# Transposing x on the TensorEngine instead of loading it twice, splitting the normalised h into two buffers, one of which shares SBUF with the adjacency split parts

A Trainium2 kernel in raw Bass, reviewed for correctness before it was run.

## The reference

~~~python
import numpy as np
import jax
import jax.numpy as jnp
def _softmax(x, axis=-1):
    return jax.nn.softmax(x, axis=axis)
def _gelu(x):
    return jax.nn.gelu(x, approximate=True)
def _silu(x):
    return jax.nn.silu(x)
def _sigmoid(x):
    return jax.nn.sigmoid(x)
def _layernorm(x, axis=-1, eps=1e-05):
    m = jnp.mean(x, axis=axis, keepdims=True)
    v = jnp.var(x, axis=axis, keepdims=True)
    return (x - m) / jnp.sqrt(v + eps)
def _scatter_add(tgt, idx, src, axis=0):
    return tgt.at[idx].add(src)
def _segment_sum(src, seg, n):
    return jax.ops.segment_sum(src, seg, n)
kernel_name = 'mk_adj_preln_d1_adj_r2_ef0f2d'
def setup_inputs(seed: int=0):
    np.random.seed(seed)
    _w = jnp.asarray
    def _rec_inputs():
        import jax
        import jax.numpy as jnp
        _gk = jax.random.key(seed)
        x = -0.0005207 + 1.001 * jax.random.normal(jax.random.fold_in(_gk, 1), (8192, 128), jnp.float32)
        _w = (1.0 + jnp.arange(8192, dtype=jnp.float32)) ** (-0.5)
        _w = _w / _w.mean()
        _pij = jnp.clip(0.000244141 * _w[:, None] * _w[None, :], 0.0, 1.0)
        _a = jax.random.uniform(jax.random.fold_in(_gk, 2), (8192, 8192)) < _pij
        _a = jnp.logical_or(_a, jnp.eye(8192, dtype=bool))
        _af = _a.astype(jnp.float32)
        _af = _af * jax.random.uniform(jax.random.fold_in(_gk, 3), (8192, 8192), jnp.float32, 0.05, 1)
        adj = _af
        return (x, adj)
    x, adj = _rec_inputs()
    def _L0_gnn_setup():
        import jax, jax.numpy as jnp
        import numpy as np
        ALPHA = 0.1
        N, F = (8192, 128)
        key = jax.random.key(seed)
        k1, k2, k3 = jax.random.split(key, 3)
        x = jax.random.normal(k1, (N, F), dtype=jnp.float32)
        adj = jax.random.uniform(k2, (N, N), dtype=jnp.float32)
        h = jax.random.normal(k3, (N, F), dtype=jnp.float32)
        return {'x': x, 'adj': adj, 'h': h}
    _L0_gnn_all = _L0_gnn_setup()
    _L0_gnn_in = {k: v for k, v in _L0_gnn_all.items() if k in ('h',)}
    del _L0_gnn_all
    return {'x': x, 'adj': adj, 'L0_gnn_h': _L0_gnn_in['h']}
def reference(x, adj, L0_gnn_h):
    import jax
    import jax.numpy as jnp
    def _L0_gnn_ref(x, adj, h):
        import jax, jax.numpy as jnp
        import numpy as np
        ALPHA = 0.1
        N, F = (8192, 128)
        return (1.0 - ALPHA) * (adj @ x) + ALPHA * h
    h = jnp.maximum(_layernorm(x, axis=-1), 0.0)
    x = x + _L0_gnn_ref(h, adj, L0_gnn_h)
    return x
_drawn_inputs = setup_inputs
def setup_inputs(seed=0):
    import zlib
    import numpy as np
    out = dict(_drawn_inputs(seed))
    spreads = {}
    factors = {}
    for name, (base, spread) in spreads.items():
        noise = np.random.default_rng([zlib.crc32(name.encode()), seed]).standard_normal(out[name].shape)
        drawn = base * np.exp(spread * noise) if base else spread * noise
        out[name] = jnp.asarray(drawn.astype(out[name].dtype))
    for name, factor in factors.items():
        out[name] = (out[name] * factor).astype(out[name].dtype)
    return out
~~~

## The kernel before

This version passed the check below.

~~~python
from contextlib import ExitStack
import concourse.bass as bass
from concourse import mybir
F32 = mybir.dt.float32
F32R = mybir.dt.float32r
ALU = mybir.AluOpType
ACT = mybir.ActivationFunctionType
ALPHA = 0.1
EPS = 1e-05
P = 128
BM = 512
TILES_U = 4
SPLIT = (3, 2)
TILES_G = TILES_U * len(SPLIT)
SPLIT_G = sum(SPLIT)
FIRST = 10
LAST = 14
RING = 8
SLOTS = 2
HALF = 4096.0
BELOW = 1.0 - 2.0 ** -13
def gnn_layer(nc, x_rows, adj_t, x_t, h_t, out_t):
    F = x_rows.shape[2]
    KT = x_rows.shape[1]
    BLOCKS, UNITS = adj_t.shape[0], adj_t.shape[1]
    GROUPS = KT // TILES_G
    LAPS = UNITS // RING
    assert F == P and UNITS * TILES_U == KT and UNITS % RING == 0 and UNITS % len(SPLIT) == 0
    NSPLIT = [SPLIT[u % len(SPLIT)] for u in range(UNITS)]
    PART0 = [sum(NSPLIT[:u]) for u in range(UNITS)]
    assert FIRST % SLOTS == 0
    def split_units(i, u):
        return i * UNITS + (u - FIRST)
    with ExitStack() as ctx:
        def sb(name, shape, dt=F32):
            return ctx.enter_context(nc.sbuf_tensor(name, shape, dt))
        def sem(name):
            return ctx.enter_context(nc.semaphore(name))
        h_sb = sb("h_sb", [P, KT, F])
        h1_sb = sb("h1_sb", [P, sum(NSPLIT), F], F32R)
        h2_sb = sb("h2_sb", [P, sum(NSPLIT), F], F32R)
        e_sb = sb("e_sb", [P, sum(NSPLIT), F], F32R)
        adj_sb = sb("adj_sb", [P, RING, TILES_U, BM])
        a1_sb = sb("a1_sb", [P, SLOTS, max(SPLIT), BM], F32R)
        a2_sb = sb("a2_sb", [P, SLOTS, max(SPLIT), BM], F32R)
        d_sb = sb("d_sb", [P, SLOTS, max(SPLIT), BM], F32R)
        xt_sb = sb("xt_sb", [P, BM])
        ht_sb = sb("ht_sb", [P, BM])
        small_sb = sb("small_sb", [P, BM])
        out_sb = sb("out_sb", [P, BM])
        stats = sb("stats", [P, TILES_G, 6])
        mean2 = sb("mean2", [P, TILES_G])
        shift = sb("shift", [P, TILES_G])
        gap = sb("gap", [P, TILES_G])
        gap2 = sb("gap2", [P, TILES_G])
        spread = sb("spread", [P, TILES_G])
        within = sb("within", [P, TILES_G])
        var = sb("var", [P, TILES_G])
        std = sb("std", [P, TILES_G])
        rough = sb("rough", [P, TILES_G])
        square = sb("square", [P, TILES_G])
        error = sb("error", [P, TILES_G])
        rstd = sb("rstd", [P, TILES_G])
        large = ctx.enter_context(nc.psum_tensor("large", [P, BM], F32))
        small = ctx.enter_context(nc.psum_tensor("small", [P, BM], F32))
        x_loaded = sem("x_loaded")
        adj_loaded = [sem(f"adj_loaded{j}") for j in range(RING)]
        base_loaded = sem("base_loaded")
        unit_used = sem("unit_used")
        ln_step = sem("ln_step")
        var_ready = sem("var_ready")
        std_ready = sem("std_ready")
        rstd_ready = sem("rstd_ready")
        scale_ready = sem("scale_ready")
        h_ready = sem("h_ready")
        h1_ready = sem("h1_ready")
        e_ready = sem("e_ready")
        h_split = sem("h_split")
        a1_ready = sem("a1_ready")
        a2_ready = sem("a2_ready")
        d_ready = sem("d_ready")
        a1_free = sem("a1_free")
        parts_free = sem("parts_free")
        small_ready = sem("small_ready")
        small_copied = sem("small_copied")
        large_copied = sem("large_copied")
        base_summed = sem("base_summed")
        partly_summed = sem("partly_summed")
        out_ready = sem("out_ready")
        stored = sem("stored")
        block = ctx.enter_context(nc.Block())
        @block.sync
        def _(sp):
            def load_x(g):
                sp.dma_start(h_sb[:, g * TILES_G:(g + 1) * TILES_G, :],
                             x_rows[:, g * TILES_G:(g + 1) * TILES_G, :]).then_inc(x_loaded, 16)
            def load_unit(i, u):
                sp.dma_start(adj_sb[:, u % RING, :, :], adj_t[i, u]).then_inc(adj_loaded[u % RING], 16)
            def load_base(i):
                sp.dma_start(xt_sb[:, :], x_t[i]).then_inc(base_loaded, 16)
                sp.dma_start(ht_sb[:, :], h_t[i]).then_inc(base_loaded, 16)
            load_x(0)
            for u in range(UNITS):
                if u >= RING:
                    sp.wait_ge(unit_used, u - RING + 1)
                load_unit(0, u)
                if u + 1 < GROUPS:
                    sp.wait_ge(x_loaded, 16 * (u + 1))
                    load_x(u + 1)
            load_base(0)
            with sp.Fori(1, BLOCKS) as i:
                for u in range(UNITS):
                    sp.wait_ge(unit_used, i * UNITS + (u - RING + 1))
                    load_unit(i, u)
                    if u == RING + 4:
                        sp.wait_ge(out_ready, i)
                        load_base(i)
        @block.tensor
        def _(pe):
            def split_products(i, u, first, last):
                s, n, count = u % SLOTS, NSPLIT[u], split_units(i, u) + 1
                if first and not isinstance(i, int):
                    pe.wait_ge(small_copied, i)
                pe.wait_ge(a1_ready, count)
                for k in range(n):
                    nc.tensor.matmul(small[:, :], h1_sb[:, PART0[u] + k, :], a1_sb[:, s, k, :],
                                     start=(first and k == 0), stop=False)
                pe.wait_ge(a2_ready, count)
                for k in range(n):
                    mm = nc.tensor.matmul(small[:, :], h2_sb[:, PART0[u] + k, :], a2_sb[:, s, k, :],
                                          start=False, stop=(last and k == n - 1))
                if last:
                    mm.then_inc(small_ready, 1)
                if first and not isinstance(i, int):
                    pe.wait_ge(large_copied, i)
                pe.wait_ge(d_ready, count)
                for k in range(n):
                    mm = nc.tensor.matmul(large[:, :], e_sb[:, PART0[u] + k, :], d_sb[:, s, k, :],
                                          start=(u == 0 and k == 0), stop=False)
                    if k == 0:
                        mm.then_inc(a1_free, 1)
                mm.then_inc(parts_free, 1)
            def plain_products(i, u, k0):
                pe.wait_ge(adj_loaded[u % RING], i * (16 * LAPS) + 16 * (u // RING + 1))
                for k in range(k0, TILES_U):
                    mm = nc.tensor.matmul(large[:, :], h_sb[:, u * TILES_U + k, :], adj_sb[:, u % RING, k, :],
                                          start=(u == 0 and k == 0), stop=(u == UNITS - 1 and k == TILES_U - 1))
                mm.then_inc(unit_used, 1)
            for u in range(UNITS):
                if u % len(SPLIT) == 0:
                    pe.wait_ge(h_ready, u // len(SPLIT) + 1)
                if u >= FIRST:
                    if u % len(SPLIT) == 0 or u == FIRST:
                        pe.wait_ge(h_split, u // len(SPLIT) + 1)
                    split_products(0, u, u == FIRST, u == UNITS - 1)
                plain_products(0, u, NSPLIT[u] if u >= FIRST else 0)
            with pe.Fori(1, BLOCKS - 1) as i:
                for u in range(UNITS):
                    split_products(i, u, u == 0, u == UNITS - 1)
                    plain_products(i, u, NSPLIT[u])
            pe.wait_ge(small_copied, BLOCKS - 1)
            pe.wait_ge(large_copied, BLOCKS - 1)
            for u in range(UNITS):
                if u < LAST:
                    split_products(BLOCKS - 1, u, u == 0, u == LAST - 1)
                plain_products(BLOCKS - 1, u, NSPLIT[u] if u < LAST else 0)
        @block.scalar
        def _(act):
            def deviation(g):
                act.wait_ge(var_ready, g + 1)
                nc.scalar.activation(std[:, :], var[:, :], ACT.Sqrt).then_inc(std_ready, 1)
            def normalise(g):
                act.wait_ge(scale_ready, g + 1)
                for k in range(TILES_G):
                    tile = h_sb[:, bass.ds(g * TILES_G + k, 1), :]
                    last = nc.scalar.activation(tile, tile, ACT.Relu, scale=rstd[:, k:k + 1],
                                                bias=shift[:, k:k + 1])
                last.then_inc(h_ready, 1)
            def leading_h(g):
                act.wait_ge(h_ready, g + 1)
                for j, n in enumerate(SPLIT):
                    last = nc.scalar.activation(h1_sb[:, bass.ds(g * SPLIT_G + sum(SPLIT[:j]), n), :],
                                                h_sb[:, bass.ds(g * TILES_G + j * TILES_U, n), :],
                                                ACT.Copy, scale=BELOW / HALF)
                last.then_inc(h1_ready, 1)
            def scale_e(g):
                act.wait_ge(e_ready, g + 1)
                part = e_sb[:, bass.ds(g * SPLIT_G, SPLIT_G), :]
                nc.scalar.activation(part, part.bitcast(F32), ACT.Copy, scale=HALF).then_inc(h_split, 1)
            deviation(0)
            normalise(0)
            with act.Fori(1, GROUPS) as g:
                deviation(g)
                leading_h(g - 1)
                normalise(g)
                scale_e(g - 1)
            leading_h(GROUPS - 1)
            scale_e(GROUPS - 1)
            def copy_small(i):
                act.wait_ge(small_ready, i)
                nc.scalar.activation(small_sb[:, :], small[:, :], ACT.Copy,
                                     scale=(1.0 - ALPHA) * (HALF + 1.0)).then_inc(small_copied, 1)
            def copy_large(i):
                act.wait_ge(unit_used, i * UNITS)
                nc.scalar.activation(out_sb[:, :], large[:, :], ACT.Copy,
                                     scale=1.0 - ALPHA).then_inc(large_copied, 1)
            def store(i):
                act.wait_ge(out_ready, i)
                act.dma_start(out_t[i - 1], out_sb[:, :]).then_inc(stored, 16)
            def leading_part(i, u):
                s, n = u % SLOTS, NSPLIT[u]
                act.wait_ge(adj_loaded[u % RING], i * (16 * LAPS) + 16 * (u // RING + 1))
                act.wait_ge(a1_free, split_units(i, u) + 1)
                nc.scalar.activation(a1_sb[:, s, 0:n, :], adj_sb[:, u % RING, 0:n, :],
                                     ACT.Copy, scale=BELOW).then_inc(a1_ready, 1)
            def rest(i, u):
                if u == 0:
                    copy_small(i)
                if u == 1:
                    copy_large(i)
                if u == 8:
                    store(i)
                if u == UNITS - 1:
                    act.wait_ge(stored, i * 16)
            for u in range(FIRST, UNITS):
                leading_part(0, u)
            with act.Fori(1, BLOCKS - 1) as i:
                for u in range(UNITS):
                    leading_part(i, u)
                    rest(i, u)
            for u in range(UNITS):
                if u < LAST:
                    leading_part(BLOCKS - 1, u)
                rest(BLOCKS - 1, u)
            copy_small(BLOCKS)
            copy_large(BLOCKS)
            store(BLOCKS)
            act.wait_ge(stored, 16 * BLOCKS)
        @block.vector
        def _(dve):
            dve.sem_inc(a1_free, SLOTS)
            dve.sem_inc(parts_free, SLOTS)
            def normalisation(g):
                STEPS = 6
                dve.wait_ge(x_loaded, g * 16 + 16)
                for k in range(TILES_G):
                    last = nc.vector.bn_stats(stats[:, k, :], h_sb[:, bass.ds(g * TILES_G + k, 1), :])
                last.then_inc(ln_step, 1)
                dve.wait_ge(ln_step, g * STEPS + 1)
                nc.vector.tensor_tensor(gap[:, :], stats[:, :, 1], stats[:, :, 4], ALU.subtract)
                nc.vector.tensor_tensor(spread[:, :], stats[:, :, 2], stats[:, :, 5], ALU.add)
                nc.vector.tensor_tensor(mean2[:, :], stats[:, :, 1], stats[:, :, 4],
                                        ALU.add).then_inc(ln_step, 1)
                dve.wait_ge(ln_step, g * STEPS + 2)
                nc.vector.tensor_scalar(within[:, :], spread[:, :], 1.0 / F, EPS, ALU.mult, ALU.add)
                nc.vector.scalar_tensor_tensor(gap2[:, :], gap[:, :], 0.25, gap[:, :],
                                               ALU.mult, ALU.mult).then_inc(ln_step, 1)
                dve.wait_ge(ln_step, g * STEPS + 3)
                nc.vector.tensor_tensor(var[:, :], within[:, :], gap2[:, :], ALU.add).then_inc(var_ready, 1)
                dve.wait_ge(std_ready, g + 1)
                nc.vector.reciprocal(rough[:, :], std[:, :]).then_inc(ln_step, 1)
                dve.wait_ge(ln_step, g * STEPS + 4)
                nc.vector.tensor_tensor(square[:, :], rough[:, :], rough[:, :], ALU.mult).then_inc(ln_step, 1)
                dve.wait_ge(ln_step, g * STEPS + 5)
                nc.vector.scalar_tensor_tensor(error[:, :], square[:, :], -0.5, var[:, :],
                                               ALU.mult, ALU.mult).then_inc(ln_step, 1)
                dve.wait_ge(ln_step, g * STEPS + 6)
                if not isinstance(g, int):
                    dve.wait_ge(h_ready, g)
                nc.vector.scalar_tensor_tensor(rstd[:, :], error[:, :], 1.5, rough[:, :],
                                               ALU.add, ALU.mult).then_inc(rstd_ready, 1)
                dve.wait_ge(rstd_ready, g + 1)
                nc.vector.scalar_tensor_tensor(shift[:, :], mean2[:, :], -0.5, rstd[:, :],
                                               ALU.mult, ALU.mult).then_inc(scale_ready, 1)
            def trailing_h(g):
                dve.wait_ge(h1_ready, g + 1)
                for j, n in enumerate(SPLIT):
                    part = bass.ds(g * SPLIT_G + sum(SPLIT[:j]), n)
                    h = h_sb[:, bass.ds(g * TILES_G + j * TILES_U, n), :]
                    h1 = h1_sb[:, part, :].bitcast(F32)
                    nc.vector.scalar_tensor_tensor(h2_sb[:, part, :], h1, -HALF, h, ALU.mult, ALU.add)
                    last = nc.vector.scalar_tensor_tensor(e_sb[:, part, :], h1, -(HALF + 1.0), h,
                                                          ALU.mult, ALU.add)
                last.then_inc(e_ready, 1)
            normalisation(0)
            with dve.Fori(1, GROUPS) as g:
                normalisation(g)
                trailing_h(g - 1)
            trailing_h(GROUPS - 1)
            def base(i):
                dve.wait_ge(base_loaded, i * 32 + 32)
                nc.vector.scalar_tensor_tensor(xt_sb[:, :], ht_sb[:, :], ALPHA, xt_sb[:, :],
                                               ALU.mult, ALU.add).then_inc(base_summed, 1)
            def finish(i):
                dve.wait_ge(base_summed, i)
                dve.wait_ge(small_copied, i)
                nc.vector.tensor_tensor(xt_sb[:, :], xt_sb[:, :], small_sb[:, :],
                                        ALU.add).then_inc(partly_summed, 1)
                dve.wait_ge(partly_summed, i)
                dve.wait_ge(large_copied, i)
                nc.vector.tensor_tensor(out_sb[:, :], out_sb[:, :], xt_sb[:, :],
                                        ALU.add).then_inc(out_ready, 1)
            def trailing_parts(i, u):
                s, n, count = u % SLOTS, NSPLIT[u], split_units(i, u) + 1
                a = adj_sb[:, u % RING, 0:n, :]
                a1 = a1_sb[:, s, 0:n, :].bitcast(F32)
                dve.wait_ge(a1_ready, count)
                dve.wait_ge(parts_free, count)
                nc.vector.tensor_tensor(a2_sb[:, s, 0:n, :], a, a1, ALU.subtract).then_inc(a2_ready, 1)
                nc.vector.scalar_tensor_tensor(d_sb[:, s, 0:n, :], a1, 1.0 + 1.0 / HALF, a,
                                               ALU.mult, ALU.subtract).then_inc(d_ready, 1)
            for u in range(FIRST, UNITS):
                trailing_parts(0, u)
            base(0)
            with dve.Fori(1, BLOCKS - 1) as i:
                for u in range(UNITS):
                    trailing_parts(i, u)
                    if u == 2:
                        finish(i)
                    if u == 12:
                        base(i)
            for u in range(LAST):
                trailing_parts(BLOCKS - 1, u)
                if u == 2:
                    finish(BLOCKS - 1)
                if u == 12:
                    base(BLOCKS - 1)
            finish(BLOCKS)
def kernel(x, adj, L0_gnn_h):
    import numpy as np
    import concourse.bacc as bacc
    from concourse.bass_utils import run_bass_kernel_spmd
    x, adj, h = (np.asarray(a) for a in (x, adj, L0_gnn_h))
    N, F = x.shape
    blocks, units = N // BM, N // (P * TILES_U)
    def transposed_blocks(a):
        return np.ascontiguousarray(a.reshape(blocks, BM, F).transpose(0, 2, 1))
    arrays = {
        "x_rows": np.ascontiguousarray(x.reshape(N // P, P, F).transpose(1, 0, 2)),
        "adj_t": np.ascontiguousarray(adj.reshape(blocks, BM, units, TILES_U, P).transpose(0, 2, 4, 3, 1)),
        "x_t": transposed_blocks(x),
        "h_t": transposed_blocks(h),
    }
    nc = bacc.Bacc("TRN2", target_bir_lowering=False, num_devices=1)
    args = [nc.dram_tensor(name, a.shape, F32, kind="ExternalInput").ap() for name, a in arrays.items()]
    out = nc.dram_tensor("out_t", (blocks, F, BM), F32, kind="ExternalOutput").ap()
    gnn_layer(nc, *args, out)
    r = run_bass_kernel_spmd(nc, [arrays], core_ids=[0])
    return np.ascontiguousarray(r.results[0]["out_t"].transpose(0, 2, 1).reshape(N, F))
~~~

## The change

The change loads x only once, in transposed form. That copy feeds the residual sum directly and is turned by TensorEngine transposes into a double-buffered PSUM area, from which the layer norm reads. The normalised h is kept as `plain_h`, used in fp32 throughout, and `early_h`, used in fp32 until its split form `h1_sb`/`h2_sb`/`e_sb` takes over. To make room, `early_h` lies under the buffers for the split adjacency parts, the split starts at unit 12, and the DMA scratch is reduced.

~~~diff
--- before.py
+++ after.py
@@ -12,21 +12,21 @@
 TILES_U = 4
 SPLIT = (3, 2)
 TILES_G = TILES_U * len(SPLIT)
 SPLIT_G = sum(SPLIT)
-FIRST = 10
+FIRST = 12
 LAST = 14
 RING = 8
 SLOTS = 2
 HALF = 4096.0
 BELOW = 1.0 - 2.0 ** -13
-def gnn_layer(nc, x_rows, adj_t, x_t, h_t, out_t):
-    F = x_rows.shape[2]
-    KT = x_rows.shape[1]
+def gnn_layer(nc, adj_t, x_t, h_t, out_t):
+    GROUPS, F = x_t.shape[0], x_t.shape[1]
     BLOCKS, UNITS = adj_t.shape[0], adj_t.shape[1]
-    GROUPS = KT // TILES_G
+    KT = GROUPS * TILES_G
+    BT = BM // P
     LAPS = UNITS // RING
-    assert F == P and UNITS * TILES_U == KT and UNITS % RING == 0 and UNITS % len(SPLIT) == 0
+    assert F == P and UNITS * TILES_U == KT and BLOCKS * BT == KT and UNITS % RING == 0 and UNITS % len(SPLIT) == 0
     NSPLIT = [SPLIT[u % len(SPLIT)] for u in range(UNITS)]
     PART0 = [sum(NSPLIT[:u]) for u in range(UNITS)]
     assert FIRST % SLOTS == 0
     def split_units(i, u):
@@ -35,18 +35,21 @@
         def sb(name, shape, dt=F32):
             return ctx.enter_context(nc.sbuf_tensor(name, shape, dt))
         def sem(name):
             return ctx.enter_context(nc.semaphore(name))
-        h_sb = sb("h_sb", [P, KT, F])
+        x_sb = sb("x_sb", [P, KT, P])
+        plain_h = sb("plain_h", [P, KT - sum(NSPLIT), F])
         h1_sb = sb("h1_sb", [P, sum(NSPLIT), F], F32R)
         h2_sb = sb("h2_sb", [P, sum(NSPLIT), F], F32R)
         e_sb = sb("e_sb", [P, sum(NSPLIT), F], F32R)
         adj_sb = sb("adj_sb", [P, RING, TILES_U, BM])
+        with nc.sbuf_tensor("early_h", [P, sum(NSPLIT), F], F32) as early_h:
+            pass
         a1_sb = sb("a1_sb", [P, SLOTS, max(SPLIT), BM], F32R)
         a2_sb = sb("a2_sb", [P, SLOTS, max(SPLIT), BM], F32R)
         d_sb = sb("d_sb", [P, SLOTS, max(SPLIT), BM], F32R)
-        xt_sb = sb("xt_sb", [P, BM])
-        ht_sb = sb("ht_sb", [P, BM])
+        base_sb = sb("base_sb", [P, BM])
+        identity = sb("identity", [P, P])
         small_sb = sb("small_sb", [P, BM])
         out_sb = sb("out_sb", [P, BM])
         stats = sb("stats", [P, TILES_G, 6])
         mean2 = sb("mean2", [P, TILES_G])
@@ -62,10 +65,14 @@
         error = sb("error", [P, TILES_G])
         rstd = sb("rstd", [P, TILES_G])
         large = ctx.enter_context(nc.psum_tensor("large", [P, BM], F32))
         small = ctx.enter_context(nc.psum_tensor("small", [P, BM], F32))
+        rows = ctx.enter_context(nc.psum_tensor("rows", [P, 2 * TILES_G, F], F32))
         x_loaded = sem("x_loaded")
         adj_loaded = [sem(f"adj_loaded{j}") for j in range(RING)]
+        rows_ready = sem("rows_ready")
+        cleared = sem("cleared")
+        identity_ready = sem("identity_ready")
         base_loaded = sem("base_loaded")
         unit_used = sem("unit_used")
         ln_step = sem("ln_step")
         var_ready = sem("var_ready")
@@ -91,15 +98,13 @@
         block = ctx.enter_context(nc.Block())
         @block.sync
         def _(sp):
             def load_x(g):
-                sp.dma_start(h_sb[:, g * TILES_G:(g + 1) * TILES_G, :],
-                             x_rows[:, g * TILES_G:(g + 1) * TILES_G, :]).then_inc(x_loaded, 16)
+                sp.dma_start(x_sb[:, g * TILES_G:(g + 1) * TILES_G, :], x_t[g]).then_inc(x_loaded, 16)
             def load_unit(i, u):
                 sp.dma_start(adj_sb[:, u % RING, :, :], adj_t[i, u]).then_inc(adj_loaded[u % RING], 16)
             def load_base(i):
-                sp.dma_start(xt_sb[:, :], x_t[i]).then_inc(base_loaded, 16)
-                sp.dma_start(ht_sb[:, :], h_t[i]).then_inc(base_loaded, 16)
+                sp.dma_start(base_sb[:, :], h_t[i]).then_inc(base_loaded, 16)
             load_x(0)
             for u in range(UNITS):
                 if u >= RING:
                     sp.wait_ge(unit_used, u - RING + 1)
@@ -114,10 +119,28 @@
                     load_unit(i, u)
                     if u == RING + 4:
                         sp.wait_ge(out_ready, i)
                         load_base(i)
+        @block.gpsimd
+        def _(pool):
+            nc.gpsimd.memset(identity[:, :], 0.0).then_inc(cleared, 1)
+            pool.wait_ge(cleared, 1)
+            nc.gpsimd.affine_select(out=identity[:, :], in_=identity[:, :], compare_op=ALU.not_equal, fill=1.0,
+                                    base=0, pattern=[[-1, P]], channel_multiplier=1).then_inc(identity_ready, 1)
         @block.tensor
         def _(pe):
+            def turn(g):
+                pe.wait_ge(x_loaded, 16 * (g + 1))
+                if g >= 2:
+                    pe.wait_ge(h_ready, g - 1)
+                for k in range(TILES_G):
+                    mm = nc.tensor.transpose(rows[:, g % 2 * TILES_G + k, :], x_sb[:, g * TILES_G + k, :],
+                                             identity[:, :])
+                mm.then_inc(rows_ready, 1)
+            def stationary(u, k):
+                if k >= NSPLIT[u]:
+                    return plain_h[:, u * TILES_U - PART0[u] + k - NSPLIT[u], :]
+                return early_h[:, PART0[u] + k, :]
             def split_products(i, u, first, last):
                 s, n, count = u % SLOTS, NSPLIT[u], split_units(i, u) + 1
                 if first and not isinstance(i, int):
                     pe.wait_ge(small_copied, i)
@@ -142,12 +165,17 @@
                 mm.then_inc(parts_free, 1)
             def plain_products(i, u, k0):
                 pe.wait_ge(adj_loaded[u % RING], i * (16 * LAPS) + 16 * (u // RING + 1))
                 for k in range(k0, TILES_U):
-                    mm = nc.tensor.matmul(large[:, :], h_sb[:, u * TILES_U + k, :], adj_sb[:, u % RING, k, :],
+                    mm = nc.tensor.matmul(large[:, :], stationary(u, k), adj_sb[:, u % RING, k, :],
                                           start=(u == 0 and k == 0), stop=(u == UNITS - 1 and k == TILES_U - 1))
                 mm.then_inc(unit_used, 1)
+            pe.wait_ge(identity_ready, 1)
+            turn(0)
+            turn(1)
             for u in range(UNITS):
+                if 2 <= u < GROUPS:
+                    turn(u)
                 if u % len(SPLIT) == 0:
                     pe.wait_ge(h_ready, u // len(SPLIT) + 1)
                 if u >= FIRST:
                     if u % len(SPLIT) == 0 or u == FIRST:
@@ -171,19 +199,22 @@
                 nc.scalar.activation(std[:, :], var[:, :], ACT.Sqrt).then_inc(std_ready, 1)
             def normalise(g):
                 act.wait_ge(scale_ready, g + 1)
                 for k in range(TILES_G):
-                    tile = h_sb[:, bass.ds(g * TILES_G + k, 1), :]
-                    last = nc.scalar.activation(tile, tile, ACT.Relu, scale=rstd[:, k:k + 1],
-                                                bias=shift[:, k:k + 1])
+                    j, t = k // TILES_U, k % TILES_U
+                    if t < SPLIT[j]:
+                        tile = early_h[:, bass.ds(g * SPLIT_G + sum(SPLIT[:j]) + t, 1), :]
+                    else:
+                        at = j * TILES_U - sum(SPLIT[:j + 1]) + t
+                        tile = plain_h[:, bass.ds(g * (TILES_G - SPLIT_G) + at, 1), :]
+                    last = nc.scalar.activation(tile, rows[:, bass.ds(g % 2 * TILES_G + k, 1), :], ACT.Relu,
+                                                scale=rstd[:, k:k + 1], bias=shift[:, k:k + 1])
                 last.then_inc(h_ready, 1)
             def leading_h(g):
                 act.wait_ge(h_ready, g + 1)
-                for j, n in enumerate(SPLIT):
-                    last = nc.scalar.activation(h1_sb[:, bass.ds(g * SPLIT_G + sum(SPLIT[:j]), n), :],
-                                                h_sb[:, bass.ds(g * TILES_G + j * TILES_U, n), :],
-                                                ACT.Copy, scale=BELOW / HALF)
-                last.then_inc(h1_ready, 1)
+                part = bass.ds(g * SPLIT_G, SPLIT_G)
+                nc.scalar.activation(h1_sb[:, part, :], early_h[:, part, :], ACT.Copy,
+                                     scale=BELOW / HALF).then_inc(h1_ready, 1)
             def scale_e(g):
                 act.wait_ge(e_ready, g + 1)
                 part = e_sb[:, bass.ds(g * SPLIT_G, SPLIT_G), :]
                 nc.scalar.activation(part, part.bitcast(F32), ACT.Copy, scale=HALF).then_inc(h_split, 1)
@@ -221,8 +252,9 @@
                 if u == 8:
                     store(i)
                 if u == UNITS - 1:
                     act.wait_ge(stored, i * 16)
+            act.wait_ge(unit_used, FIRST)
             for u in range(FIRST, UNITS):
                 leading_part(0, u)
             with act.Fori(1, BLOCKS - 1) as i:
                 for u in range(UNITS):
@@ -241,11 +273,11 @@
             dve.sem_inc(a1_free, SLOTS)
             dve.sem_inc(parts_free, SLOTS)
             def normalisation(g):
                 STEPS = 6
-                dve.wait_ge(x_loaded, g * 16 + 16)
+                dve.wait_ge(rows_ready, g + 1)
                 for k in range(TILES_G):
-                    last = nc.vector.bn_stats(stats[:, k, :], h_sb[:, bass.ds(g * TILES_G + k, 1), :])
+                    last = nc.vector.bn_stats(stats[:, k, :], rows[:, bass.ds(g % 2 * TILES_G + k, 1), :])
                 last.then_inc(ln_step, 1)
                 dve.wait_ge(ln_step, g * STEPS + 1)
                 nc.vector.tensor_tensor(gap[:, :], stats[:, :, 1], stats[:, :, 4], ALU.subtract)
                 nc.vector.tensor_tensor(spread[:, :], stats[:, :, 2], stats[:, :, 5], ALU.add)
@@ -273,33 +305,31 @@
                 nc.vector.scalar_tensor_tensor(shift[:, :], mean2[:, :], -0.5, rstd[:, :],
                                                ALU.mult, ALU.mult).then_inc(scale_ready, 1)
             def trailing_h(g):
                 dve.wait_ge(h1_ready, g + 1)
-                for j, n in enumerate(SPLIT):
-                    part = bass.ds(g * SPLIT_G + sum(SPLIT[:j]), n)
-                    h = h_sb[:, bass.ds(g * TILES_G + j * TILES_U, n), :]
-                    h1 = h1_sb[:, part, :].bitcast(F32)
-                    nc.vector.scalar_tensor_tensor(h2_sb[:, part, :], h1, -HALF, h, ALU.mult, ALU.add)
-                    last = nc.vector.scalar_tensor_tensor(e_sb[:, part, :], h1, -(HALF + 1.0), h,
-                                                          ALU.mult, ALU.add)
-                last.then_inc(e_ready, 1)
+                part = bass.ds(g * SPLIT_G, SPLIT_G)
+                h1 = h1_sb[:, part, :].bitcast(F32)
+                nc.vector.scalar_tensor_tensor(h2_sb[:, part, :], h1, -HALF, early_h[:, part, :],
+                                               ALU.mult, ALU.add)
+                nc.vector.scalar_tensor_tensor(e_sb[:, part, :], h1, -(HALF + 1.0), early_h[:, part, :],
+                                               ALU.mult, ALU.add).then_inc(e_ready, 1)
             normalisation(0)
             with dve.Fori(1, GROUPS) as g:
                 normalisation(g)
                 trailing_h(g - 1)
             trailing_h(GROUPS - 1)
             def base(i):
-                dve.wait_ge(base_loaded, i * 32 + 32)
-                nc.vector.scalar_tensor_tensor(xt_sb[:, :], ht_sb[:, :], ALPHA, xt_sb[:, :],
+                dve.wait_ge(base_loaded, i * 16 + 16)
+                nc.vector.scalar_tensor_tensor(base_sb[:, :], base_sb[:, :], ALPHA, x_sb[:, bass.ds(i * BT, BT), :],
                                                ALU.mult, ALU.add).then_inc(base_summed, 1)
             def finish(i):
                 dve.wait_ge(base_summed, i)
                 dve.wait_ge(small_copied, i)
-                nc.vector.tensor_tensor(xt_sb[:, :], xt_sb[:, :], small_sb[:, :],
+                nc.vector.tensor_tensor(base_sb[:, :], base_sb[:, :], small_sb[:, :],
                                         ALU.add).then_inc(partly_summed, 1)
                 dve.wait_ge(partly_summed, i)
                 dve.wait_ge(large_copied, i)
-                nc.vector.tensor_tensor(out_sb[:, :], out_sb[:, :], xt_sb[:, :],
+                nc.vector.tensor_tensor(out_sb[:, :], out_sb[:, :], base_sb[:, :],
                                         ALU.add).then_inc(out_ready, 1)
             def trailing_parts(i, u):
                 s, n, count = u % SLOTS, NSPLIT[u], split_units(i, u) + 1
                 a = adj_sb[:, u % RING, 0:n, :]
@@ -332,17 +362,17 @@
     from concourse.bass_utils import run_bass_kernel_spmd
     x, adj, h = (np.asarray(a) for a in (x, adj, L0_gnn_h))
     N, F = x.shape
     blocks, units = N // BM, N // (P * TILES_U)
-    def transposed_blocks(a):
-        return np.ascontiguousarray(a.reshape(blocks, BM, F).transpose(0, 2, 1))
+    def transposed(a, rows):
+        return np.ascontiguousarray(a.reshape(-1, rows, F).transpose(0, 2, 1))
     arrays = {
-        "x_rows": np.ascontiguousarray(x.reshape(N // P, P, F).transpose(1, 0, 2)),
         "adj_t": np.ascontiguousarray(adj.reshape(blocks, BM, units, TILES_U, P).transpose(0, 2, 4, 3, 1)),
-        "x_t": transposed_blocks(x),
-        "h_t": transposed_blocks(h),
+        "x_t": transposed(x, TILES_G * P),
+        "h_t": transposed(h, BM),
     }
-    nc = bacc.Bacc("TRN2", target_bir_lowering=False, num_devices=1)
+    nc = bacc.Bacc("TRN2", target_bir_lowering=False, num_devices=1,
+                   dynamic_dma_scratch_size=4096)
     args = [nc.dram_tensor(name, a.shape, F32, kind="ExternalInput").ap() for name, a in arrays.items()]
     out = nc.dram_tensor("out_t", (blocks, F, BM), F32, kind="ExternalOutput").ap()
     gnn_layer(nc, *args, out)
     r = run_bass_kernel_spmd(nc, [arrays], core_ids=[0])
~~~

## The check

The check is the build for the chip, then a run in the instruction-level simulator with its race detector on. The run must end, and the outputs must be finite and agree with the reference within bounds. The ways it can end:

A. it passes
B. a data race: two accesses to the same memory (SBUF, PSUM or DRAM) that nothing orders, a PSUM bank conflict among them
C. a semaphore race: a wait that different increments can meet, or an increment or clear that is not ordered with a wait and can change what the wait sees
D. deadlock or hang: instructions wait on each other for ever, whether the build finds the cycle, the simulator stops, or the run times out
E. NaN or inf turns up in an output or on the way
F. wrong values: finite, but they differ from the reference by more than the check allows
G. a read of memory that was never written or still holds another tile's data, or an access out of bounds
H. the build refuses the kernel: no space, an operand or instruction that the hardware rules do not allow, or a check of the builder such as low-precision accumulation
I. the chip stops the program with an error

## The review, before the run

Sizes: UNITS = 16, BLOCKS = 16, GROUPS = 8, KT = 64, `sum(NSPLIT)` = 40, `plain_h` has 24 tiles.

**SBUF space.** In KiB per partition: x 32, plain_h 12, h1/h2/e 60, adj 64, a1/a2/d 36, and about 7 for the rest. The total is about 211. That exceeds the usual 208 but fits once the scratch falls to 4 KiB. `early_h` (20 KiB) is opened and closed just before `a1_sb`, so it shares bytes with a1 (12 KiB) and the first 8 KiB of a2.

**Start of the overlay.**
- PE reads `early_h` in block 0 only for u < 12, and `act.wait_ge(unit_used, FIRST)` holds the first a1 write until those reads end.
- DVE's `trailing_h(7)` reads are ordered by `e_ready`, which ACT awaits in `scale_e`.
- The a2 writes wait for `a1_ready`. No race here.

**End of the overlay.** This is the place that deserves the least trust. The last block still runs `plain_products(BLOCKS - 1, u, NSPLIT[u] if u < LAST else 0)` with LAST = 14.
- For u = 14 and 15, k starts at 0, so `stationary(u, k)` returns `early_h[:, PART0[u] + k, :]`. With `PART0[14]` = 35, these are tiles 35 to 39.
- Their bytes are 17920 to 20480 of the overlay. a2 starts at 12288, so they are a2 bytes 5632 to 8192.
- Slot 0 of a2 covers 0 to 6144 and is fully written by even units (n = 3). Slot 1 is written from 6144 to 10240 by odd units (n = 2).
- All five tiles have therefore held adjacency residuals since block 0, and nothing restores h.
- The reads are ordered after the DVE writes: PE waited on `a2_ready` for unit 13, and no a2 write follows. The race detector has nothing to report, and the values are finite.
- Five of 64 contraction tiles thus lose their h in the last block. Tiles 60 and 61 hold the diagonal of adj for rows 7680 to 7935. The lost term 0.9·a_ii·h has entries from 0.05 to 1 against h of order one, giving errors of a few tenths and up to a few units. The residuals that replace h contribute almost nothing.

**PSUM.**
- large and small take one bank each and rows takes four, so six of eight. Each parity of `rows` owns two whole banks.
- `turn(g)` waits `h_ready >= g - 1`, so ACT has finished reading group g-2, and DVE finished before that through `scale_ready`.
- `bn_stats(g+1)` and `normalise(g)` touch different banks. The transposes do not accumulate, so sharing a bank among themselves is harmless.

**Semaphores.**
- `rows_ready` reaches g+1 after `turn(g)`, matching DVE's wait.
- `base_loaded` now rises 16 per block, matching `i * 16 + 16`.
- With FIRST = 12, split counts run 0 to 3 in block 0 and then from 4, and FIRST is even, so slots alternate correctly.
- `turn(u)` needs `normalise(u-2)`, whose rows were produced earlier; no cycle. The wait for `unit_used` 12 depends only on plain units.

**x_sb.** It is never overwritten. DVE's read in `base` follows the loads through `x_loaded`, PE and `rows_ready`. Tiles i·4 to i·4+3 are the block's 512 rows.

**Indices.** `normalise` and `stationary` agree: early tile g·5 + offset; plain tiles g·3 + 0, 1, 2.

**Identity.** The memset is ordered before the select by `cleared`, and PE waits `identity_ready`. The select leaves ones on the diagonal.

**Builder doubts.** `g % 2` is taken on a loop value. `x_t[g]` as [128, 1024] is loaded into [128, 8, 128], and `base` mixes [128, 512] with [128, 4, 128]. Element counts agree, but no line of the earlier version shows such forms accepted.

Chances: A 3%, B 3%, C 1%, D 1%, E 1%, F 82%, G 3%, H 5%, I 1%.
Forecast: F.

## The result

The version read memory that it had not written, or went out of bounds.

~~~text
RuntimeError: Attempt to read data for sbuf tensor early_h (id: 12) accessed memory that's potentially conflicting with
  - a2_sb (line 36, 
~~~

## The repair

A later version passed the same check. Against the failing version:

~~~diff
--- before.py
+++ after.py
@@ -16,6 +16,7 @@
 FIRST = 12
 LAST = 14
 RING = 8
+EARLY = 4
 SLOTS = 2
 HALF = 4096.0
 BELOW = 1.0 - 2.0 ** -13
@@ -42,8 +43,7 @@
         h2_sb = sb("h2_sb", [P, sum(NSPLIT), F], F32R)
         e_sb = sb("e_sb", [P, sum(NSPLIT), F], F32R)
         adj_sb = sb("adj_sb", [P, RING, TILES_U, BM])
-        with nc.sbuf_tensor("early_h", [P, sum(NSPLIT), F], F32) as early_h:
-            pass
+        early_h = sb("early_h", [P, EARLY * SPLIT_G, F])
         a1_sb = sb("a1_sb", [P, SLOTS, max(SPLIT), BM], F32R)
         a2_sb = sb("a2_sb", [P, SLOTS, max(SPLIT), BM], F32R)
         d_sb = sb("d_sb", [P, SLOTS, max(SPLIT), BM], F32R)
@@ -139,7 +139,7 @@
             def stationary(u, k):
                 if k >= NSPLIT[u]:
                     return plain_h[:, u * TILES_U - PART0[u] + k - NSPLIT[u], :]
-                return early_h[:, PART0[u] + k, :]
+                return early_h[:, PART0[u] % (EARLY * SPLIT_G) + k, :]
             def split_products(i, u, first, last):
                 s, n, count = u % SLOTS, NSPLIT[u], split_units(i, u) + 1
                 if first and not isinstance(i, int):
@@ -202,7 +202,7 @@
                 for k in range(TILES_G):
                     j, t = k // TILES_U, k % TILES_U
                     if t < SPLIT[j]:
-                        tile = early_h[:, bass.ds(g * SPLIT_G + sum(SPLIT[:j]) + t, 1), :]
+                        tile = early_h[:, bass.ds(g % EARLY * SPLIT_G + sum(SPLIT[:j]) + t, 1), :]
                     else:
                         at = j * TILES_U - sum(SPLIT[:j + 1]) + t
                         tile = plain_h[:, bass.ds(g * (TILES_G - SPLIT_G) + at, 1), :]
@@ -211,8 +211,8 @@
                 last.then_inc(h_ready, 1)
             def leading_h(g):
                 act.wait_ge(h_ready, g + 1)
-                part = bass.ds(g * SPLIT_G, SPLIT_G)
-                nc.scalar.activation(h1_sb[:, part, :], early_h[:, part, :], ACT.Copy,
+                nc.scalar.activation(h1_sb[:, bass.ds(g * SPLIT_G, SPLIT_G), :],
+                                     early_h[:, bass.ds(g % EARLY * SPLIT_G, SPLIT_G), :], ACT.Copy,
                                      scale=BELOW / HALF).then_inc(h1_ready, 1)
             def scale_e(g):
                 act.wait_ge(e_ready, g + 1)
@@ -220,9 +220,15 @@
                 nc.scalar.activation(part, part.bitcast(F32), ACT.Copy, scale=HALF).then_inc(h_split, 1)
             deviation(0)
             normalise(0)
-            with act.Fori(1, GROUPS) as g:
+            with act.Fori(1, EARLY) as g:
                 deviation(g)
                 leading_h(g - 1)
+                normalise(g)
+                scale_e(g - 1)
+            with act.Fori(EARLY, GROUPS) as g:
+                deviation(g)
+                leading_h(g - 1)
+                act.wait_ge(unit_used, (g - EARLY + 1) * len(SPLIT))
                 normalise(g)
                 scale_e(g - 1)
             leading_h(GROUPS - 1)
@@ -253,7 +259,6 @@
                     store(i)
                 if u == UNITS - 1:
                     act.wait_ge(stored, i * 16)
-            act.wait_ge(unit_used, FIRST)
             for u in range(FIRST, UNITS):
                 leading_part(0, u)
             with act.Fori(1, BLOCKS - 1) as i:
@@ -308,9 +313,9 @@
                 dve.wait_ge(h1_ready, g + 1)
                 part = bass.ds(g * SPLIT_G, SPLIT_G)
                 h1 = h1_sb[:, part, :].bitcast(F32)
-                nc.vector.scalar_tensor_tensor(h2_sb[:, part, :], h1, -HALF, early_h[:, part, :],
-                                               ALU.mult, ALU.add)
-                nc.vector.scalar_tensor_tensor(e_sb[:, part, :], h1, -(HALF + 1.0), early_h[:, part, :],
+                h = early_h[:, bass.ds(g % EARLY * SPLIT_G, SPLIT_G), :]
+                nc.vector.scalar_tensor_tensor(h2_sb[:, part, :], h1, -HALF, h, ALU.mult, ALU.add)
+                nc.vector.scalar_tensor_tensor(e_sb[:, part, :], h1, -(HALF + 1.0), h,
                                                ALU.mult, ALU.add).then_inc(e_ready, 1)
             normalisation(0)
             with dve.Fori(1, GROUPS) as g:
@@ -371,7 +376,7 @@
         "h_t": transposed(h, BM),
     }
     nc = bacc.Bacc("TRN2", target_bir_lowering=False, num_devices=1,
-                   dynamic_dma_scratch_size=4096)
+                   dynamic_dma_scratch_size=1024)
     args = [nc.dram_tensor(name, a.shape, F32, kind="ExternalInput").ap() for name, a in arrays.items()]
     out = nc.dram_tensor("out_t", (blocks, F, BM), F32, kind="ExternalOutput").ap()
     gnn_layer(nc, *args, out)
~~~

## Which parts matter

Each of these was run through the same check:

- the repair without its part at lines 256 to 256 (from `act.wait_ge(unit_used, FIRST)`) of the failing version: passed the check
- only the part of the repair at lines 256 to 256 (from `act.wait_ge(unit_used, FIRST)`) of the failing version: failed with a data race ("RaceCondition: Single-core race (core 0) / WRITE(a1_sb) without proper synchronization with prior op READ(early_h) which is PE instruction #93, but this WRITE is only synchronized with PE instructions through #92. / Prior Instruction I-361 :  PE Matmult wait:S[adj_loaded7]>=16 out=[dt.float32@large_set:[[512, 128], [1, 512]]] in=[dt.float32@adj_sb_set+14336:[[16384, 128], [1, 512]], dt.float32@early_h_set+2304:[[5120, 128], [1, 128]]] start_tensor_calc=False stop_tensor_calc=False tile_size=(128, 128) tile_position=(0, 0) ")
- the repair without its part at lines 45 to 142 (from `with nc.sbuf_tensor("early_h", [P, sum(NSPLIT), F], F32) as early_h:`) of the failing version: read memory that it had not written, or went out of bounds ("RuntimeError: Attempt to read data for sbuf tensor early_h (id: 12) accessed memory that's uninitialized")
- the repair without its part at lines 205 to 205 (from `tile = early_h[:, bass.ds(g * SPLIT_G + sum(SPLIT[:j]) + t, 1), :]`) of the failing version: was refused by the build ("IndexError: For AP AP { tensor: Py(0x7fdb65414180), offset: Int(0), ap: BoxedI64Pairs([[2560, 128], [128, 20], [1, 128]]), const_val: None, runtime_checks: RuntimeChecks(None), dep_tracking_offset: None }, index DynSlice(start=RuntimeValue(val=BinaryOp(left=RuntimeValue(val=RegisterHandles(handles=(RegisterHandle(name="Activation_Activation___fori_1073_i_snap_1076", engine=Activation),)), min_val=4, max_val=7, guaranteed_mod_val=0, out_of_modulus=1), right=RuntimeValue(val=5, min_val=5, max_val=5, guaranteed_mod_val=0, out_of_modulus=5), op=mult), min_va")
- the repair without its part at lines 214 to 226 (from `part = bass.ds(g * SPLIT_G, SPLIT_G)`) of the failing version: was refused by the build ("IndexError: For AP AP { tensor: Py(0x7f5406714220), offset: Int(0), ap: BoxedI64Pairs([[2560, 128], [128, 20], [1, 128]]), const_val: None, runtime_checks: RuntimeChecks(None), dep_tracking_offset: None }, index DynSlice(start=RuntimeValue(val=BinaryOp(left=RuntimeValue(val=BinaryOp(left=RuntimeValue(val=RegisterHandles(handles=(RegisterHandle(name="Activation_Activation___fori_905_i_snap_908", engine=Activation),)), min_val=1, max_val=7, guaranteed_mod_val=0, out_of_modulus=1), right=RuntimeValue(val=-1, min_val=-1, max_val=-1, guaranteed_mod_val=0, out")
- the repair without its part at lines 311 to 374 (from `nc.vector.scalar_tensor_tensor(h2_sb[:, part, :], h1, -HALF, early_h[:`) of the failing version: was refused by the build ("AssertionError: ran out of SBUF while allocating tensor out_sb (dt.float32[128, 512]); need 2048B, have 1376B (base=227968, top=229344) /   line 382, in kernel: gnn_layer(nc, *args, out) /   line 53, in gnn_layer: out_sb = sb("out_sb", [P, BM])")

## Why

**The fault.** `early_h` has no space of its own. It is opened and closed before `a1_sb` is allocated:

`with nc.sbuf_tensor("early_h", [P, sum(NSPLIT), F], F32) as early_h:` / `pass`

Its 40 tiles of 512 bytes (20480 bytes per partition) lie under `a1_sb` (12288 bytes) and the first 8192 bytes of `a2_sb`. That is safe only if nothing reads `early_h` from bytes that the split parts have overwritten. One use breaks this, in the last block:

`plain_products(BLOCKS - 1, u, NSPLIT[u] if u < LAST else 0)`

**Order of events.**
- In block 0, units 0 to 11 read `early_h`. `act.wait_ge(unit_used, FIRST)` holds the first `a1_sb` write until they are done.
- From unit 12 of block 0 to unit 13 of block 15, k starts at `NSPLIT[u]`, so `stationary` returns only `plain_h`.
- Units 14 and 15 of block 15 start at k = 0 and take `early_h[:, PART0[u] + k, :]`. With `PART0[14]` = 35 and `PART0[15]` = 38, these are tiles 35 to 39.
- Tile 35 starts at byte 17920, which is byte 5632 of `a2_sb`. That is the end of slot 0, last written by unit 12 of that block. Tiles 36 to 39 are the start of slot 1, last written by unit 13.

All five tiles lie in `a2_sb`, the tensor the message names. The message gives neither tile nor trip; this is the only late read the code contains.

**The check does not go by addresses alone.** In the repair without lines 45 to 142, the overlay stays but `normalise` fills only tiles 0 to 19. The first PE read beyond them is tile 20 at unit 8, which lies under `a1_sb`. That run reported "uninitialized", not a conflict. Shared addresses alone therefore do not bring the conflict message.

**What cures it.** `early_h = sb("early_h", [P, EARLY * SPLIT_G, F])` gives the buffer its own 20 tiles, used as a ring of four groups.
- The wait `act.wait_ge(unit_used, (g - EARLY + 1) * len(SPLIT))` keeps group g from overwriting group g-4 before PE has used it.
- Units 14 and 15 belong to group 7, the last to fill ring slot 3. `PART0[14] % 20` = 15, so the late reads find h. This is a cure, and the outputs passed the comparison.

The index changes at 205, 214 to 226 and 311 follow from the ring. Leaving out 205 or 214 to 226 was refused with an `IndexError`. The smaller DMA scratch pays for the part of that space that was not free. Without the last part, `out_sb` needed 2048 bytes and had 1376.

**What is not part of it.** Removing `act.wait_ge(unit_used, FIRST)` does not matter in the repair, which passed with the wait kept. In the failing version that wait is needed. Removing it alone gave a race on `a1_sb` against a PE read at offset 2304, which is tile 18. That is the first matmul of unit 7: 64 transposes and 28 matmuls precede it, making it #93.

**Not settled.** No run moved the buffer alone, since the parts depend on each other. A smaller repair would be `LAST = 16`, so that the last block never reads `early_h`; not run.

## On a chip

By the code, yes: the last block would multiply adjacency residuals instead of h in five of 64 contraction tiles, so output rows 7680 to 7935, whose diagonal entries of adj lie in two of those tiles, would be finite and wrong; rows 7936 to 8191 would lose only the few off-diagonal terms that fall in them. The reads are ordered after the `a2_sb` writes, so the harm would not depend on timing; this rests on the code and no chip run is shown.

## The review in hindsight

The review named the cause exactly: units 14 and 15 of the last block, tiles 35 to 39, bytes of `a2_sb` that nothing restores. It forecast F, though, and gave G 3%.

The step that went wrong is the one from "The race detector has nothing to report, and the values are finite." to wrong outputs. By the code both halves hold: the reads are ordered after the writes, and the residuals are finite. What went unchecked is whether the run would reach the comparison at all. `early_h` and `a2_sb` are two tensors, and the reads go through the name `early_h` to bytes last written under the name `a2_sb`. The code shows this in the closed `with` block followed by `a1_sb` and `a2_sb`. Here the matmul's read, which finds another tensor's data, is refused when it happens, before any output is compared.

The review's reading of the start of the overlay was right. The run that removed only `act.wait_ge(unit_used, FIRST)` raced at that place.

## What to carry to other kernels

When a buffer is laid under others, list every read of the old name to the end of the program, peeled last trips included, and set each against the first write under a new name. A wait at the handover covers only the reads it waits for; a later read of overwritten bytes that nothing restores finds the other tensor's data however well ordered it is. Here the simulator refused such a read, naming the tensor that by the code last wrote the bytes, and stopped before any value was compared.
